# A change to a kernel

A Trainium2 kernel in raw Bass. Each change is traced through the code before it is run; then its result is given, and at the end why.

## The inputs

The reference program's inputs, by name, type and shape:

~~~text
x: float32 [8, 512, 512]
ctx_1024: float32 [8, 77, 512]
L0_xattn_Wq: float32 [512, 512]
L0_xattn_bq: float32 [512]
L0_xattn_Wk: float32 [512, 512]
L0_xattn_bk: float32 [512]
L0_xattn_Wv: float32 [512, 512]
L0_xattn_bv: float32 [512]
L0_xattn_Wo: float32 [512, 512]
L0_xattn_bo: float32 [512]
L0_ffn_ln1_weight: float32 [512]
L0_ffn_ln1_bias: float32 [512]
L0_ffn_ln2_weight: float32 [512]
L0_ffn_ln2_bias: float32 [512]
L0_ffn_qkv_weight: float32 [768, 512]
L0_ffn_proj_weight: float32 [512, 512]
L0_ffn_router_weight: float32 [512, 8]
L0_ffn_moe_w1: float32 [8, 512, 1024]
L0_ffn_moe_w2: float32 [8, 1024, 512]
~~~

## The kernel

This version passes the check below. Parts that the changes do not touch are left out, as marked.

~~~python
from contextlib import ExitStack
import concourse.bass as bass
from concourse import mybir
F32 = mybir.dt.float32
F32R = mybir.dt.float32r
I32 = mybir.dt.int32
F16 = mybir.dt.float16
ALU = mybir.AluOpType
ACT = mybir.ActivationFunctionType
X = mybir.AxisListType.X
P = 128
S = 8
L = 512
D = 512
KT = D // P
H = 16
DH = D // H
SK = 77
NKV = 4
HQ = H // NKV
QKV = D + 2 * NKV * DH
NC = L // P
NT = S * NC
N = S * L
E = 8
# ... lines 26 to 28 left out
BPE = CAP // P
NBLK = E * BPE
GB = 2
GPE = BPE // GB
NG = E * GPE
EPS = 1e-5
SCALE = float(DH) ** -0.5
MASKED = -2.0 ** 100
TB = 32
FX = 7
# ... lines 39 to 52 stand in the diff
    CONSTS += _n
CROSS = 27456
class At:
    def __init__(self, c, off, period=8):
# ... lines 57 to 59 left out
    def count(self, k, i=0):
        if isinstance(self.c, int):
            return k * (self.period * self.c + self.off) + i
        return self.c * (k * self.period) + (k * self.off + i)
    def turns(self, ring, k=16, i=0):
        return (self.c * (k * (self.period // ring))) + (k * (self.off // ring) + i)
    def within(self, n):
        return not isinstance(self.c, int) or 0 <= self.period * self.c + self.off < n
def need(engine, sem, value):
    if not isinstance(value, int) or value > 0:
        engine.wait_ge(sem, value)
def need_apart(engine, *waits):
    waits = [(sem, v if isinstance(v, int) else engine.to_reg(v)) for sem, v in waits]
    if not all(isinstance(v, int) for _, v in waits):
        engine.wait_ge(waits[0][0], 1)
    for sem, v in waits:
        need(engine, sem, v)
def bc(ap, axis, shape):
    return ap.unsqueeze(axis).to_broadcast(shape)
def build(nc, a, out):
# ... lines 80 to 84 left out
    with whole:
        def sem(name):
            return whole.enter_context(nc.semaphore(name))
        def keeper(stack):
            def sb(name, shape, dt=F32):
                return stack.enter_context(nc.sbuf_tensor(name, shape, dt))
            return sb
        sb = keeper(whole)
# ... lines 93 to 98 left out
        with lasting:
# ... lines 100 to 107 left out
            with scratch:
                choice = routing_buffers(keeper(scratch))
        main = ExitStack()
        with main:
            build_main(nc, a, x2d, mid, out2d, z2d, small, logits, tops, choice, rows, weights, groups, keeper(main), sem)
        experts = ExitStack()
        with experts:
            build_experts(nc, out2d, z2d, small, rows, weights, groups, keeper(experts), sem)
LP = 4
FF = LP + 10
STEPS = NT + FF + 6
EARLY_LOW = FF
KEY_BANKS = (6, 7, 0, 1, 2, 3, 4, 5)
# ... lines 121 to 138 stand in the diff
    jobs += [("z2t", ft, 0, 1), ("pv", tp, 0, 1), ("pj", fo, 0, 1)]
    return [job for job in jobs if job[1] is not None]
def own_bank(kind, t, j):
# ... lines 142 to 160 left out
        for kind, t, j, half in psum_jobs(i):
# ... lines 162 to 169 left out
def build_main(nc, a, x2d, mid, out2d, z2d, small, logits, tops, choice, row_table, weights, groups, sb, sem):
    ident, ln1w, ln1b, ln2w, ln2b, bq, bk, mask, blocks = (
# ... lines 172 to 174 left out
    wo = [sb("wo_hi", [P, KT, D], F32R), sb("wo_lo", [P, KT, D], F32R)]
# ... lines 176 to 180 left out
    xT = [sb("xT_hi", [P, KT, 2 * P], F32R), sb("xT_lo", [P, KT, 2 * P], F32R)]
    qT = sb("qT", [P, KT, 2 * P])
    pr = sb("pr", [P, 2, 4, 4, SK])
    pT = sb("pT", [SK, 4, 4, P])
# ... lines 185 to 190 left out
    expo = sb("expo", [P, 2])
    fx = sb("fx", [P, FX, D])
# ... lines 193 to 220 left out
    bnx, bnf, bnh = sb("bnx", [P, 6]), sb("bnf", [P, 6]), sb("bnh", [P, 6])
    mvx, mvf, mvh = sb("mvx", [P, 2, 2]), sb("mvf", [P, 2, 2]), sb("mvh", [P, 2, 2])
    wx, wf, wh = sb("wx", [P, 1]), sb("wf", [P, 2]), sb("wh", [P, 1])
    rx, shift_x, rf, rh = sb("rx", [P, 2]), sb("shift_x", [P, 2]), sb("rf", [P, 8, 2]), sb("rh", [P, 2])
    shift = sb("shift", [P, 8])
    gap, ex = sb("gap", [P, 1]), sb("ex", [P, 2])
# ... lines 227 to 231 left out
    with main_psum:
        ps = main_psum.enter_context(nc.psum_tensor("main_ps", [P, 8, 512], F32))
        small_in, wv_in, wq_in, wo_in, qkv_in, pj_in, bias_in, tok_in = (
            sem(n) for n in ("small_in", "wv_in", "wq_in", "wo_in", "qkv_in", "pj_in", "bias_in", "tok_in"))
        keys_in = [sem(f"keys_in{k}") for k in range(KT)]
        xa_in = [sem(f"xa_in{n}") for n in range(3)]
        xc_in = [sem(f"xc_in{n}") for n in range(2)]
        fx_in = [sem(f"fx_in{n}") for n in range(FX)]
        x2_out = [sem(f"x2_out{n}") for n in range(2)]
        z2_out = [sem(f"z2_out{n}") for n in range(4)]
        base_out = [sem(f"base_out{n}") for n in range(FX)]
        names = ("tok_done key_mm key_done val_mm val_done wq_hi wq_lo wo_hi wo_lo piece_hi piece_lo "
                 "stat_x rstd_x normed_x xt_mm xt_hi xt_lo q_mm q_evac s_mm shifted exp_done rec_done shared pt_mm "
                 "pt_evac pv_mm o_hi o_lo wo_mm bias_x x2_done stat_f rstd_f shift_f z_done zt_mm y_done z_hi z_lo "
# ... lines 246 to 252 stand in the diff
        read_out = {
            "key": lambda t, j: (s["key_done"], t + 1), "val": lambda t, j: (s["val_done"], t + 1),
            "pt": lambda t, j: (s["pt_evac"], 4 * t + j + 1), "xt": lambda t, j: (s["xt_lo"], t + 1),
            "zt": lambda t, j: (s["y_done"], 4 * t + 4), "o2": lambda t, j: (s["ao_done"], t + 1),
# ... lines 257 to 263 left out
        def bank(kind, t, j=0):
# ... lines 265 to 273 left out
        def link(engine, name, counter, instruction):
            counter[0] += 1
            instruction.then_inc(s[name], 1)
            engine.wait_ge(s[name], counter[0])
# ... lines 278 to 285 left out
        def weight_piece(i):
            n = i - 3
            if not 0 <= n < 8:
                return None
# ... lines 290 to 298 stand in the diff
        block = main_psum.enter_context(nc.Block())
        @block.sync
        def _(sp):
# ... lines 302 to 319 left out
            for i in range(STEPS):
# ... lines 321 to 343 left out
                if f is not None:
# ... lines 345 to 348 left out
                    for j in range(4):
                        sp.dma_start(fx[TB * j:TB * (j + 1), f % FX, :], block_rows(mid, f, j))\
                          .then_inc(fx_in[f % FX], 16)
                if i == LATE - 1:
                    sp.wait_ge(s["x2_done"], NT)
                    sp.dma_start(choice["consts"], a["routing_consts"]).then_inc(const_in, 16)
                    sp.dma_start(choice["product"][:, 0:3 * P], a["routing_orders"]).then_inc(const_in, 16)
                for j in FIRST_PIECES.get(i, ()):
                    sp.wait_ge(s["x2_done"], NT)
                    weights["load"](sp, 0, 0, 0, j)
            for f in range(NT - FX, NT):
                sp.wait_ge(base_out[f % FX], 64 * (f // FX + 1))
            for f in range(NT - 4, NT):
                sp.wait_ge(z2_out[f % 4], 64 * (f // 4 + 1))
        @block.gpsimd
        def _(pool):
            linked = [0]
# ... lines 366 to 373 stand in the diff
                    for half in range(2):
                        pool.wait_ge(s["rec_done"], 2 * t + half + 1)
                        shares = pr[:, t % 2, 2 * half:2 * half + 2, :, :].rearrange("p b g k -> p (b g) k")
                        pool.tensor_tensor(shares, shares, bc(rec[:, t % 2, 8 * half:8 * half + 8], 2, [P, 8, SK]),
                                           ALU.mult).then_inc(s["shared"], 1)
                f = tile(i, FF + 4)
                if f is not None:
                    pool.wait_ge(s["stat_h"], f + 1)
# ... lines 382 to 394 stand in the diff
                        .then_inc(s["wo_lo"], 1)
                f = tile(i, FF)
                if f is not None:
# ... lines 398 to 402 left out
                if f is not None:
# ... lines 404 to 406 left out
                    shape = [P, NKV, 4, DH]
                    pool.tensor_tensor(vbd[:, :, :, :],
                                       bc(vn[:, f % 2, :].rearrange("p (g d) -> p g d", g=NKV), 2, shape),
                                       blocks.unsqueeze(1).unsqueeze(3).to_broadcast(shape), ALU.mult)\
                        .then_inc(s["v_spread"], 1)
                t = tile(i, LP)
                if t is not None:
# ... lines 414 to 435 stand in the diff
                    later = ex[:, f % 2:f % 2 + 1]
                    link(pool, "pool_link", linked, pool.tensor_scalar(share_sum[:, :], later, 1.0, None, ALU.add))
                    link(pool, "pool_link", linked,
                         pool.tensor_tensor(share[:, 0:1], share_sum[:, :], expo2[:, :], ALU.pow))
# ... lines 440 to 443 left out
                    pool.tensor_scalar(h1[:, f % 4, D:ZW], same[:, :], share[:, 1:2], None, ALU.max)\
                        .then_inc(s["weighed"], 1)
                piece = weight_piece(i)
                if piece is not None:
                    n, raw, halves, _ = piece
# ... lines 449 to 453 left out
                if i == LATE:
                    pool.wait_ge(s["x2_done"], NT)
                    pool.memset(groups["xg"][:, :, :, :], 0.0).then_inc(s["xg_cleared"], 1)
                for j in FIRST_PIECES.get(i - 1, ()):
                    weights["low"](pool, 0, 0, j)
            pool.wait_ge(s["xg_cleared"], 1)
        @block.scalar
        def _(act):
            def norm_x(t):
                act.wait_ge(s["rstd_x"], t + 1)
                act.activation(xa[:, t % 3, :], xa[:, t % 3, :], ACT.Identity, bias=shift_x[:, t % 2:t % 2 + 1],
                               scale=rx[:, t % 2:t % 2 + 1]).then_inc(s["normed_x"], 1)
            for t in range(2):
# ... lines 467 to 472 stand in the diff
                    act.wait_ge(s["pv_mm"], t + 1)
                    need(act, s["wo_mm"], t)
                    act.activation(oT[0][:, :, :], parts(bank("pv", t)), ACT.Copy).then_inc(s["o_hi"], 1)
# ... lines 476 to 479 left out
            for i in range(STEPS):
                t = tile(i, 1)
                if t is not None:
                    act.wait_ge(s["xt_mm"], t + 1)
                    need(act, s["q_mm"], 2 * (t // 2))
                    act.activation(xT[0][:, :, (t % 2) * P:(t % 2 + 1) * P], parts(bank("xt", t)), ACT.Copy)\
                        .then_inc(s["xt_hi"], 1)
                if i == 2:
                    act.wait_ge(tok_in, 32)
                    act.activation(token_sel[:, :], x2[0:TB, 0, 0:P], ACT.Copy)
                    act.activation(token_mask[:, :], x2[0:TB, 1, :], ACT.Copy).then_inc(s["tok_done"], 1)
                    act.wait_ge(wo_in, 16)
                    act.activation(wo[0][:, :, :], ro, ACT.Copy).then_inc(s["wo_hi"], 1)
                t = tile(i, LP)
                if t is not None:
                    for j in range(4):
                        act.wait_ge(s["pt_mm"], 4 * t + j + 1)
                        need(act, s["pv_mm"], t)
# ... lines 498 to 503 stand in the diff
                    need(act, s["o2_mm"], f)
                    act.activation(p2T, parts(bank("p2t", f)), ACT.Copy).then_inc(s["p2t_evac"], 1)
                f = tile(i, FF)
                if f is not None:
# ... lines 508 to 510 left out
                    for k in range(KT):
                        act.activation(y[:, k, :], bank("zt", f)[:, k * P:(k + 1) * P], ACT.Identity,
                                       bias=ln1b[:, k:k + 1], scale=ln1w[:, k:k + 1]).then_inc(s["y_done"], 1)
                    act.wait_ge(s["y_done"], 4 * f + 4)
                    need(act, s["qkv_mm"], 2 * (f - 1))
                    act.activation(zT[f % 2][0][:, :, :], y, ACT.Copy).then_inc(s["z_hi"], 1)
# ... lines 517 to 529 left out
                if f is not None:
                    act.wait_ge(s["shift_f"], f + 1)
# ... lines 532 to 534 left out
                    act.activation(h1[:, f % 4, 0:D], fx[:, f % FX, :], ACT.Identity, bias=shift[:, f % 8:f % 8 + 1],
                                   scale=rf[:, f % 8, 1:2]).then_inc(s["h0_done"], 1)
                f = tile(i, FF + 2)
                if f is not None:
                    act.wait_ge(s["s2_sub"], f + 1)
                    act.activation(p2, p2, ACT.Exp, scale=SCALE).then_inc(s["exp2"], 1)
                f = tile(i, FF + 3)
                if f is not None:
                    act.wait_ge(s["ao_done"], f + 1)
                    need(act, s["pj_mm"], f)
# ... lines 545 to 556 stand in the diff
                    act.activation(logits[:, f, :], bank("lg", f)[:, 0:E], ACT.Copy).then_inc(s["lg_evac"], 1)
                f = tile(i, FF + 1)
                if f is not None:
                    act.wait_ge(s["qkv_mm"], 2 * f + 2)
                    need(act, s["v_spread"], f - 1)
                    act.activation(vn[:, f % 2, :], bank("qkv", f, 1)[:, P:2 * P], ACT.Copy).then_inc(s["v_kept"], 1)
# ... lines 563 to 566 left out
                if f is not None:
                    act.wait_ge(s["z2t_mm"], f + 1)
                    need(act, s["lg_mm"], f)
                    for k in range(KT):
                        act.activation(y2[:, k, :], bank("z2t", f)[:, k * P:(k + 1) * P], ACT.Identity,
                                       bias=ln2b[:, k:k + 1], scale=ln2w[:, k:k + 1]).then_inc(s["y2_done"], 1)
# ... lines 573 to 575 left out
                if f is not None:
                    act.wait_ge(s["gap"], f + 1)
                    need(act, s["weighed"], f - 1)
                    act.activation(ex[:, f % 2:f % 2 + 1], gap[:, :], ACT.Exp).then_inc(s["gap_exp"], 1)
                piece = weight_piece(i)
                if piece is not None:
                    n, raw, halves, arrived = piece
                    act.wait_ge(arrived, 16)
                    act.activation(halves[0], raw, ACT.Copy).then_inc(s["piece_hi"], 1)
# ... lines 585 to 610 stand in the diff
            def chained(instruction):
                link(dve, "dve_link", linked, instruction)
            def stats(src, bn, mv):
                chained(dve.bn_stats(bn[:, :], src))
                return dve.bn_aggr(mv, bn[:, :])
            def stats_x(t):
                dve.wait_ge(xa_in[t % 3], 16 * (t // 3 + 1))
                need(dve, s["stat_x"], t)
                need(dve, s["rstd_x"], t - 1)
                stats(xa[:, t % 3, :], bnx, mvx[:, t % 2, :]).then_inc(s["stat_x"], 1)
            first, equal, hot, rest = (choice[n] for n in ("first", "equal", "hot", "rest"))
            start, width = CONST_PLACES["ranks"]
            ranks = choice["consts"][:, start:start + width]
            def choose(n, a, b):
                shape = [P, b - a, E]
                ranked = bc(ranks, 1, shape)
                some = equal[:, 0:b - a, :]
                dve.wait_ge(s["consts_done"], 1)
# ... lines 629 to 637 left out
                dve.tensor_tensor(choice["both"][:, a:b, :], hot[:, 0, a:b, :], hot[:, 1, a:b, :], ALU.add)\
                   .then_inc(s["counted"], 1)
            def last_tile(t):
# ... lines 641 to 648 left out
                dve.tensor_tensor(choice["both"][:, t, :], hot[:, 0, t, :], hot[:, 1, t, :], ALU.add)\
                   .then_inc(s["counted"], 1)
            def find_slots():
                within, wi, ri, row, blk, over, base, block_start = (
# ... lines 653 to 656 left out
                dve.wait_ge(s["prefixed"], 1)
                chained(dve.tensor_tensor(product, hot, bc(places, 1, [P, 2, NT, E]), ALU.mult))
                chained(dve.tensor_reduce(within, product, X, ALU.add))
                dve.tensor_scalar(over, within, float(CAP), 1000.0, ALU.is_ge, ALU.mult)
# ... lines 661 to 668 stand in the diff
            def one_hots():
                row, blk, ramps, number = (choice[c] for c in ("row16", "blk", "ramps", "number"))
# ... lines 671 to 685 stand in the diff
                table = ps[:, place["table", 0, 0], 0:NBLK]
                empty, negative, token = (choice[c] for c in ("empty", "negative", "token"))
                dve.wait_ge(s["tabled"], 2 * NT // BATCH)
                dve.tensor_scalar(negative, table, 0.0, N / 2.0 - 1, ALU.is_lt, ALU.add)
# ... lines 690 to 698 left out
            def take_keys(first, end):
                for n in range(first, end):
                    m, h = divmod(n, 2)
                    dve.wait_ge(s["key_mm"], n + 1)
                    dve.tensor_scalar(kT[:, m, h * HC:(h + 1) * HC], bank("key", n)[:, 0:HC], bk[:, m:m + 1], None,
                                      ALU.add).then_inc(s["key_done"], 1)
            def low_halves(i):
# ... lines 706 to 711 left out
                if t is not None:
                    dve.wait_ge(s["xt_hi"], t + 1)
                    half = slice((t % 2) * P, (t % 2 + 1) * P)
# ... lines 715 to 726 stand in the diff
                if f is not None:
                    dve.wait_ge(s["h0_done"], f + 1)
                    dve.wait_ge(s["pj_mm"], f + 1)
                    dve.tensor_tensor(h1[:, f % 4, 0:D], bank("pj", f), h1[:, f % 4, 0:D], ALU.add)\
# ... lines 731 to 738 stand in the diff
                    dve.wait_ge(s["wo_mm"], t + 1)
                    dve.wait_ge(s["bias_x"], t + 1)
                    dve.wait_ge(s["tok_done"], 1)
# ... lines 742 to 747 stand in the diff
                    scores = bank("s2", f).rearrange("p (b k) -> p b k", b=16)
                    need(dve, s["p2t_mm"], f)
                    chained(dve.tensor_reduce(nm2[:, :], scores, X, ALU.max, negate=True))
                    dve.tensor_tensor(p2, scores, bc(nm2[:, :], 2, [P, 16, TB]), ALU.add).then_inc(s["s2_sub"], 1)
                f = tile(i, FF + 3)
                if f is not None:
                    dve.wait_ge(s["o2_mm"], f + 1)
                    need(dve, s["a_lo"], f)
                    dve.transpose(ao, bank("o2", f)).then_inc(s["ao_done"], 1)
# ... lines 757 to 791 left out
                if t is not None and t < S:
                    dve.wait_ge(s["val_mm"], t + 1)
                    dve.wait_ge(bias_in, 32)
                    dve.tensor_tensor(va[:, t, :, :], bank("val", t)[0:SK, :].rearrange("p (h d) -> p h d", h=H),
                                      bv.rearrange("p (h d) -> p h d", h=H), ALU.add).then_inc(s["val_done"], 1)
                f = tile(i, FF + 1)
                if f is not None:
# ... lines 799 to 801 left out
                    dve.transpose(hq, parts(bank("qkv", f, 0))).then_inc(s["q_turned"], 1)
# ... lines 803 to 808 left out
                f = tile(i, FF + 5)
                if f is not None:
                    dve.wait_ge(s["lg_evac"], f + 1)
# ... lines 812 to 824 stand in the diff
                    for half in range(2):
                        heads = slice(8 * half, 8 * half + 8)
                        dve.wait_ge(s["exp_done"], 2 * t + half + 1)
                        shares = pr[:, t % 2, 2 * half:2 * half + 2, :, :].rearrange("p b g k -> p (b g) k")
# ... lines 829 to 831 left out
                if f is not None:
                    dve.wait_ge(s["rstd_f"], f + 1)
                    dve.wait_ge(s["val_mm"], S)
                    need(dve, s["zt_mm"], f)
                    dve.tensor_scalar(z, fx[:, f % FX, :], mvf[:, f % 2, 0:1], rf[:, f % 8, 0:1],
                                      ALU.subtract, ALU.mult).then_inc(s["z_done"], 1)
# ... lines 838 to 842 left out
        def _(pe):
            def transposes(kind, t, src):
                bank_free(pe, kind, t)
# ... lines 846 to 857 stand in the diff
                    if f + 1 < NT:
                        pe.matmul(places[:, f + 1:NT, :], same_seq, bc(both, 1, [P, NT - 1 - f, E]), start=False,
                                  stop=False)
                    last = pe.matmul(places[:, f, :], ahead, both, start=False, stop=f == NT - 1)
                return last
# ... lines 863 to 871 left out
            for i in range(STEPS):
                tx, tq, tp, tw = tile(i, 1), tile(i, 2), tile(i, LP), tile(i, LP + 1)
                fz, fq, fs, fo, ft, fr = (tile(i, FF + n) for n in range(6))
                if tx is not None:
                    pe.wait_ge(s["normed_x"], tx + 1)
# ... lines 877 to 969 left out
                if tp is not None:
                    pe.wait_ge(s["pt_evac"], 4 * tp + 4)
                    need(pe, s["val_done"], min(tp + 1, S))
                    bank_free(pe, "pv", tp)
                    for g in range(4):
                        for b in range(4):
                            last = pe.matmul(bank("pv", tp)[b * DH:(b + 1) * DH, g * P:(g + 1) * P],
                                             va[:, tp % S, 4 * g + b, :], pT[:, b, g, :], start=True, stop=True)
                    last.then_inc(s["pv_mm"], 1)
                if fo is not None:
                    pe.wait_ge(s["a_lo"], fo + 1)
# ... lines 981 to 995 stand in the diff
                                     stop=b == 2 * NT // BATCH - 1 and n == BATCH - 1)
# ... lines 997 to 1005 stand in the diff
               "negative": sb("negative", [P, NBLK]), "token": sb("token", [P, NBLK])}
    for name in ("first", "within", "row", "over", "base", "block_start"):
        buffers[name] = sb(name, [P, 2, NT])
# ... lines 1009 to 1012 left out
PER = 2 * GPE
TURN = (2, 3, 1, 4, 0)
def table_col(g, b):
    e, turn = divmod(g.s, GPE)
    at = At(g.c, g.off - turn + TURN[turn], PER)
    return at.count(GB, b)
def expert_weights(a, sb, sem):
# ... lines 1020 to 1022 left out
    raw_in = [sem(f"raw_in{i}") for i in range(2)]
    s = {n: sem("e_" + n) for n in ("w_hi", "w_lo", "fc1_mm", "fc2_mm")}
# ... lines 1025 to 1031 left out
        last = At(c, GPE * p - GPE - 1, PER)
# ... lines 1033 to 1060 left out
def build_experts(nc, out2d, z2d, small, rows_table, weights, groups, sb, sem):
    ident, ln2w, ln2b = small["ident"], small["ln2w"], small["ln2b"]
# ... lines 1063 to 1066 left out
    xg, yk, gl, og = (groups[n] for n in ("xg", "yk", "gl", "og"))
    xT = [[sb(f"gT_{p}{h}", [P, KT, GB * P], F32R) for h in range(2)] for p in range(2)]
# ... lines 1069 to 1072 left out
    with ExitStack() as st:
        pT = st.enter_context(nc.psum_tensor("gather_ps", [P, GB, 512], F32))
        pH = st.enter_context(nc.psum_tensor("hidden_ps", [P, 4, 512], F32))
        pY = st.enter_context(nc.psum_tensor("expert_ps", [P, GB, 512], F32))
# ... lines 1077 to 1083 stand in the diff
                step(0, i)
            with engine.Fori(1, NG // PER) as c:
                for i in range(PER):
# ... lines 1087 to 1094 left out
        def _(sp):
# ... lines 1096 to 1101 left out
        def weights_free(engine, c, p, j):
# ... lines 1103 to 1105 left out
            if j < 4:
                engine.wait_ge(s["fc1_mm"], last.count(4, 4))
            else:
                engine.wait_ge(s["fc2_mm"], last.count(GB, GB))
        def split_pieces(c, i):
# ... lines 1111 to 1113 left out
            at = (0, 2, 4, 6, 7, 8)
            return [(c, p, j) for j in range(at[g], at[g + 1])]
        @block.gpsimd
        def _(pool):
            def rows(g, k):
                return bass.IndirectOffsetOnAxis(ap=idx[:, g.s, k:k + 1], axis=0)
            def step(c, i):
                g = At(c, i - 3, PER)
                if g.within(NG):
                    pool.tensor_copy(idx[:, g.s, :], rows_table[:, bass.ds(table_col(g, 0), GB)])\
                        .then_inc(s["copied"], 1)
                    need_apart(pool, (s["copied"], g.count(1, 1)), (s["share_kept"], g.count(1, -1)))
# ... lines 1126 to 1132 stand in the diff
                if g.within(NG):
                    need_apart(pool, (s["summed"], g.count(GB, GB)))
                    for k in range(GB):
                        pool.indirect_dma_start(out=out2d[:, :], out_offset=rows(g, k), in_=og[:, k, :],
                                                in_offset=None, bounds_check=N - 1, oob_is_err=False,
                                                compute_op=ALU.add).then_inc(s["scattered"], 16)
# ... lines 1139 to 1141 left out
        def _(act):
            def step(c, i):
                g = At(c, i - 6, PER)
                if g.within(NG):
                    for q in range(4):
                        act.wait_ge(s["fc1_mm"], g.count(4, q + 1))
                        need(act, s["h_lo"], g.count(4, q - 1))
                        act.activation(gl[:, q % 2, :], pH[:, q, :], ACT.Gelu_apprx_tanh)
                        need(act, s["fc2_mm"], g.count(GB, -GB))
                        act.activation(hT[g.s % 2][0][:, 2 * q:2 * q + 2, :].rearrange("p f n -> p (f n)"), pH[:, q, :],
                                       ACT.Gelu_apprx_tanh).then_inc(s["gelu"], 1)
# ... lines 1153 to 1161 stand in the diff
        @block.vector
        def _(dve):
            def step(c, i):
                g = At(c, i - 6, PER)
                if g.within(NG):
                    par = g.s % 2
                    for q in range(4):
                        dve.wait_ge(s["gelu"], g.count(4, q + 1))
# ... lines 1170 to 1174 left out
                if g.within(NG):
                    dve.wait_ge(s["xt_mm"], g.count(1, 1))
                    dve.tensor_scalar(kept[:, g.s, :], xg[:, g.s % 2, :, expert_column(g)], 1.0, None, ALU.mult)\
                       .then_inc(s["share_kept"], 1)
                    for k in range(KT + 1):
                        if k < KT:
                            need(dve, s["xt_lo"], g.count(KT, k - 1))
                            dve.tensor_scalar(yk[:, k % 2, :].rearrange("p (b n) -> p b n", b=GB),
                                              pT[:, :, k * P:(k + 1) * P], ln2w[:, k:k + 1], ln2b[:, k:k + 1],
# ... lines 1184 to 1189 stand in the diff
                if g.within(NG):
                    for k in range(GB):
                        dve.wait_ge(s["fc2_mm"], g.count(GB, k + 1))
                        need(dve, s["scattered"], g.count(32))
                        dve.wait_ge(s["share_kept"], g.count(1, 1))
# ... lines 1195 to 1200 left out
        def _(pe):
            def first_row(g):
                return pe.value_load(rows_table[0:1, bass.ds(table_col(g, 0), 1)], min_val=0, max_val=2 * N)
            def step(c, i):
                g = At(c, i - 6, PER)
                if g.within(NG):
                    row = first_row(g)
# ... lines 1208 to 1210 left out
                    pe.wait_ge(s["xt_lo"], g.count(KT, KT))
# ... lines 1212 to 1221 left out
                            last.then_inc(s["fc1_mm"], 1)
                    with pe.Else():
                        need(pe, s["gelu"], g.count(4))
# ... lines 1225 to 1233 stand in the diff
                    last.then_inc(s["xt_mm"], 1)
                g = At(c, i - 7, PER)
                if g.within(NG):
                    row = first_row(g)
# ... lines 1238 to 1241 left out
                    pe.wait_ge(s["h_lo"], g.count(4, 4))
# ... lines 1243 to 1259 left out
def constants(np):
# ... lines 1261 to 1265 left out
    number = seq[:, None] * L + place[:, None] + np.arange(NT)[None, :] * 16 - N // 2
    number = number + (number >= 0)
    return {
# ... lines 1269 to 1271 left out
        "token_sel": np.tile(np.eye(TB, dtype=f32), (1, 4)),
        "token_mask": np.tile(np.where(allowed, 0.0, MASKED).astype(f32), (1, 16)),
        "routing_orders": np.concatenate(
# ... lines 1275 to 1281 stand in the diff
    import numpy as np
    import concourse.bacc as bacc
    from concourse.bass_utils import run_bass_kernel_spmd
# ... lines 1285 to 1309 left out
~~~

## The check

Each version is built for the chip and then run in the instruction-level simulator with its race detector on. The run must end, and the outputs must be finite and agree with the reference within bounds. A version can fail by a data race, a semaphore race, a deadlock, NaN or inf, wrong values, a read of memory that it has not written, or a refusal by the build. The simulator fills memory that was never written with NaN and refuses most reads of bytes that still belong to an earlier tile.

## Change 1, to the kernel above

~~~diff
--- before.py
+++ after.py
@@ -39,14 +39,13 @@
 HUGE = -3e38
 ZW = D + E
 BATCH = 8
-BY_ACT = 2
 SMALL_WIDTHS = (("bk", KT), ("bq", KT), ("ln1w", KT), ("ln1b", KT), ("ln2w", KT), ("ln2b", KT), ("wr", KT * E),
                 ("ident", P), ("mask", SK), ("blocks", 4))
 SMALL_PLACES, SMALL = {}, 0
 for _name, _n in SMALL_WIDTHS:
     SMALL_PLACES[_name] = (SMALL, _n)
     SMALL += _n
-CONST_WIDTHS = (("ranks", E), ("number", NT), ("one", 1), ("ramp", P))
+CONST_WIDTHS = (("ranks", E), ("number", NT), ("ramp", P))
 CONST_PLACES, CONSTS = {}, 0
 for _name, _n in CONST_WIDTHS:
     CONST_PLACES[_name] = (CONSTS, _n)
@@ -121,18 +120,18 @@
 LATE = NT + LP + 2
 FIRST_PIECES = {LATE: (0,), LATE + 2: (1,), LATE + 4: (2,), LATE + 6: (3,), LATE + 8: (4,), LATE + 9: (5,),
                 LATE + 10: (6,), LATE + 11: (7,)}
-CHOICES = ((STEPS - 4, 0, 28), (STEPS - 2, 28, 31), (STEPS, 31, 32))
+CHOICES = ((STEPS - 6, 0, 27), (STEPS - 2, 27, 31), (STEPS, 31, 32))
+COUNTS = {STEPS - 5: (0, 7, 1), STEPS - 4: (7, 15, 1), STEPS - 3: (15, 27, 1), STEPS - 1: (27, 31, 2)}
 PASSES = ((0, 0), (0, 1), (1, 0))
 def tile(i, lag):
     return i - lag if 0 <= i - lag < NT else None
 def psum_jobs(i):
     tx, tq, tp, tw = tile(i, 1), tile(i, 2), tile(i, LP), tile(i, LP + 1)
     fz, fq, fs, fo, ft, fr = (tile(i, FF + n) for n in range(6))
-    free = 1 if i < FF else 0
-    jobs = [("xt", tx, 0, free)] + [("pt", tp, j, free) for j in range(4)] + [("p2t", fo, 0, 0), ("zt", fz, 0, 0)]
+    jobs = [("xt", tx, 0, 1)] + [("pt", tp, j, 0) for j in range(4)] + [("p2t", fo, 0, 0), ("zt", fz, 0, 0)]
     if i % 2 == 0:
         jobs += [("q", tq, 0, 0), ("q", tq, 1, 0)]
-    jobs += [("wo", tw, 0, free), ("s2", fs, 0, 1), ("o2", fo, 0, 1), ("s", tq, 0, 0), ("qkv", fq, 0, 1),
+    jobs += [("wo", tw, 0, 0), ("s2", fs, 0, 1), ("o2", fo, 0, 1), ("s", tq, 0, 0), ("qkv", fq, 0, 1),
              ("lg", fr, 0, 1), ("qkv", fq, 1, 1)]
     if tq is not None and tq < S:
         jobs += [("val", tq, 0, 1)]
@@ -246,7 +245,7 @@
                  "qkv_mm q_turned k_turned v_kept v_spread s2_mm s2_sub exp2 rec2_done shared2 p2t_mm p2t_evac "
                  "o2_mm ao_done a_hi a_lo pj_mm h0_done h1_done stat_h rstd_h z2_done base_done z2t_mm y2_done "
                  "lg_mm lg_evac cleared dve_link pool_link "
-                 "consts_done counted gap gap_exp weighed prefixed found blks act_rows hots tabled xg_cleared dist").split()
+                 "consts_done counted gap gap_exp weighed prefixed blks hots tabled xg_cleared").split()
         s = {n: sem(n) for n in names}
         const_in = sem("const_in")
         place, ousted = psum_plan()
@@ -290,9 +289,9 @@
             if n < 4:
                 return n, rqkv[:, n, :], [w[:, n, :] for w in wqkv], qkv_in
             return n, rpj[:, n - 4, :], [w[:, n - 4, :] for w in wpj], pj_in
-        def chosen(i, lag):
+        def chosen(i):
             for n, (at, first_tile, end) in enumerate(CHOICES):
-                if at + lag == i:
+                if at == i:
                     return n, first_tile, end
             return None
         HC = S * SK // 2
@@ -366,8 +365,26 @@
             def power(dst, var, work):
                 link(pool, "pool_link", linked, pool.tensor_scalar(work, var, EPS, None, ALU.add))
                 return pool.tensor_tensor(dst, work, expo[:, 0:1], ALU.pow)
+            def factors(i):
+                f = tile(i, FF - 1)
+                if f is not None:
+                    pool.wait_ge(s["stat_f"], f + 1)
+                    var = mvf[:, f % 2, 1:2]
+                    pool.tensor_scalar(wf[:, 0:1], var, 1.0 + EPS, EPS * EPS, ALU.mult, ALU.add)
+                    link(pool, "pool_link", linked, pool.tensor_scalar(wf[:, 1:2], var, EPS, None, ALU.add))
+                    need(pool, s["h0_done"], f - 7)
+                    pool.tensor_tensor(rf[:, f % 8, :], wf[:, :], expo[:, :], ALU.pow).then_inc(s["rstd_f"], 1)
+                    pool.wait_ge(s["rstd_f"], f + 1)
+                    pool.tensor_scalar(shift[:, f % 8:f % 8 + 1], mvf[:, f % 2, 0:1], rf[:, f % 8, 1:2], -1.0,
+                                       ALU.mult, ALU.mult).then_inc(s["shift_f"], 1)
             link(pool, "pool_link", linked, pool.memset(expo[:, :], -0.5))
             link(pool, "pool_link", linked, pool.memset(expo2[:, :], -1.0))
+            for t in range(2):
+                pool.wait_ge(s["stat_x"], t + 1)
+                need(pool, s["normed_x"], t - 1)
+                link(pool, "pool_link", linked, power(rx[:, t % 2:t % 2 + 1], mvx[:, t % 2, 1:2], wx[:, :]))
+                pool.tensor_scalar(shift_x[:, t % 2:t % 2 + 1], mvx[:, t % 2, 0:1], rx[:, t % 2:t % 2 + 1], -1.0,
+                                   ALU.mult, ALU.mult).then_inc(s["rstd_x"], 1)
             for i in range(STEPS):
                 t = tile(i, LP - 1)
                 if t is not None:
@@ -382,13 +399,8 @@
                     power(rh[:, f % 2:f % 2 + 1], mvh[:, f % 2, 1:2], wh[:, :]).then_inc(s["rstd_h"], 1)
                     pool.tensor_tensor(fx[:, f % FX, :], fx[:, f % FX, :], h1[:, f % 4, 0:D], ALU.add)\
                         .then_inc(s["base_done"], 1)
-                t = tile(i, 0)
-                if t is not None:
-                    pool.wait_ge(s["stat_x"], t + 1)
-                    need(pool, s["normed_x"], t - 1)
-                    link(pool, "pool_link", linked, power(rx[:, t % 2:t % 2 + 1], mvx[:, t % 2, 1:2], wx[:, :]))
-                    pool.tensor_scalar(shift_x[:, t % 2:t % 2 + 1], mvx[:, t % 2, 0:1], rx[:, t % 2:t % 2 + 1], -1.0,
-                                       ALU.mult, ALU.mult).then_inc(s["rstd_x"], 1)
+                if i > LATE:
+                    factors(i)
                 if i == 2:
                     pool.wait_ge(s["wo_hi"], 1)
                     pool.tensor_tensor(wo[1][:, :, :], ro, wo[0][:, :, :].bitcast(F32), ALU.subtract)\
@@ -414,22 +426,20 @@
                     pool.wait_ge(bias_in, 32)
                     pool.wait_ge(xc_in[t % 2], 16 * (t // 2 + 1))
                     pool.tensor_tensor(xc[:, t % 2, :], xc[:, t % 2, :], bo[:, :], ALU.add).then_inc(s["bias_x"], 1)
+                t = tile(i, -1)
+                if t is not None and t > 1:
+                    pool.wait_ge(s["stat_x"], t + 1)
+                    need(pool, s["normed_x"], t - 1)
+                    link(pool, "pool_link", linked, power(rx[:, t % 2:t % 2 + 1], mvx[:, t % 2, 1:2], wx[:, :]))
+                    pool.tensor_scalar(shift_x[:, t % 2:t % 2 + 1], mvx[:, t % 2, 0:1], rx[:, t % 2:t % 2 + 1], -1.0,
+                                       ALU.mult, ALU.mult).then_inc(s["rstd_x"], 1)
                 f = tile(i, FF + 2)
                 if f is not None:
                     pool.wait_ge(s["rec2_done"], f + 1)
                     pool.tensor_tensor(p2, p2, bc(rec2[:, f % 2, :], 2, [P, 16, TB]), ALU.mult)\
                         .then_inc(s["shared2"], 1)
-                f = tile(i, FF - 1)
-                if f is not None:
-                    pool.wait_ge(s["stat_f"], f + 1)
-                    var = mvf[:, f % 2, 1:2]
-                    pool.tensor_scalar(wf[:, 0:1], var, 1.0 + EPS, EPS * EPS, ALU.mult, ALU.add)
-                    link(pool, "pool_link", linked, pool.tensor_scalar(wf[:, 1:2], var, EPS, None, ALU.add))
-                    need(pool, s["h0_done"], f - 7)
-                    pool.tensor_tensor(rf[:, f % 8, :], wf[:, :], expo[:, :], ALU.pow).then_inc(s["rstd_f"], 1)
-                    pool.wait_ge(s["rstd_f"], f + 1)
-                    pool.tensor_scalar(shift[:, f % 8:f % 8 + 1], mvf[:, f % 2, 0:1], rf[:, f % 8, 1:2], -1.0,
-                                       ALU.mult, ALU.mult).then_inc(s["shift_f"], 1)
+                if i <= LATE:
+                    factors(i)
                 f = tile(i, FF + 5)
                 if f is not None:
                     pool.wait_ge(s["gap_exp"], f + 1)
@@ -467,6 +477,13 @@
                 norm_x(t)
             act.wait_ge(wq_in, 16)
             act.activation(wq[0][:, :, :], rq, ACT.Copy).then_inc(s["wq_hi"], 1)
+            def exponentials(i):
+                t = tile(i, 2)
+                if t is not None:
+                    for half in range(2):
+                        act.wait_ge(s["shifted"], 2 * t + half + 1)
+                        shares = pr[:, t % 2, 2 * half:2 * half + 2, :, :]
+                        act.activation(shares, shares, ACT.Exp, scale=SCALE).then_inc(s["exp_done"], 1)
             def high_halves(i):
                 t = tile(i, LP)
                 if t is not None:
@@ -498,6 +515,8 @@
                         act.activation(pT[:, j, :, :],
                                        bank("pt", t, j)[0:SK, :].rearrange("p (g n) -> p g n", g=4),
                                        ACT.Copy).then_inc(s["pt_evac"], 1)
+                if 0 < i <= FF:
+                    exponentials(i - 1)
                 f = tile(i, FF + 3)
                 if f is not None:
                     act.wait_ge(s["p2t_mm"], f + 1)
@@ -545,12 +564,8 @@
                     act.activation(aT[0][:, :, :], parts(ao), ACT.Copy).then_inc(s["a_hi"], 1)
                 if i < FF:
                     high_halves(i)
-                t = tile(i, 2)
-                if t is not None:
-                    for half in range(2):
-                        act.wait_ge(s["shifted"], 2 * t + half + 1)
-                        shares = pr[:, t % 2, 2 * half:2 * half + 2, :, :]
-                        act.activation(shares, shares, ACT.Exp, scale=SCALE).then_inc(s["exp_done"], 1)
+                if i >= FF:
+                    exponentials(i)
                 f = tile(i, FF + 5)
                 if f is not None:
                     act.wait_ge(s["lg_mm"], f + 1)
@@ -585,26 +600,11 @@
                 if i == LATE:
                     act.wait_ge(const_in, 32)
                     act.activation(choice["orders"], choice["product"][:, 0:3 * P], ACT.Copy)
-                    act.activation(choice["ramp"], choice["consts"][:, CONSTS - P:CONSTS], ACT.Copy)
                     act.activation(choice["ramps"], bc(choice["consts"][:, CONSTS - P:CONSTS], 2, [P, P, BATCH]), ACT.Copy)
                     act.activation(choice["number"], choice["consts"][:, E:E + NT], ACT.Copy)\
                         .then_inc(s["consts_done"], 1)
                 for j in FIRST_PIECES.get(i - 1, ()):
                     weights["high"](act, 0, 0, j)
-            act.wait_ge(s["found"], 1)
-            for b in range(2 * NT // BATCH):
-                k, part_no = divmod(b, NT // BATCH)
-                distance = choice["distance"][:, b % 2, :, :]
-                need(act, s["act_rows"], b - 1)
-                for n in range(BY_ACT):
-                    t = part_no * BATCH + n
-                    last = act.activation(distance[:, n, :], choice["ramp"], ACT.Abs, bias=choice["row"][:, k, t:t + 1],
-                                          scale=-1.0)
-                last.then_inc(s["dist"], 1)
-                act.wait_ge(s["dist"], b + 1)
-                need(act, s["tabled"], b - 1)
-                act.activation(choice["hot_row"][:, b % 2, :, 0:BY_ACT].rearrange("p r n -> p n r"), distance, ACT.Relu,
-                               bias=choice["consts"][:, E + NT:E + NT + 1], scale=-1.0).then_inc(s["act_rows"], 1)
         @block.vector
         def _(dve):
             linked = [0]
@@ -661,8 +661,7 @@
                 chained(dve.tensor_copy(wi, within))
                 chained(dve.tensor_scalar(ri, wi, P - 1, None, ALU.bitwise_and))
                 dve.tensor_tensor(base, base, over, ALU.add)
-                dve.tensor_copy(row, ri).then_inc(s["found"], 1)
-                dve.wait_ge(s["found"], 1)
+                chained(dve.tensor_copy(row, ri))
                 dve.tensor_copy(choice["row16"], ri)
                 chained(dve.tensor_tensor(block_start, within, row, ALU.subtract))
                 chained(dve.scalar_tensor_tensor(blk, block_start, 1.0 / P, base, ALU.mult, ALU.add))
@@ -671,15 +670,14 @@
                 for b in range(2 * NT // BATCH):
                     k, part_no = divmod(b, NT // BATCH)
                     tiles = slice(part_no * BATCH, (part_no + 1) * BATCH)
-                    rest_tiles = slice(part_no * BATCH + BY_ACT, (part_no + 1) * BATCH)
-                    shape, shape_rows = [P, NBLK, BATCH], [P, P, BATCH - BY_ACT]
+                    shape, shape_rows = [P, NBLK, BATCH], [P, P, BATCH]
                     is_blk, hot_blk = choice["is_blk"][:, b % 2, :, :], choice["hot_blk"][:, b % 2, :, :]
                     need(dve, s["hots"], b - 1)
                     dve.tensor_tensor(is_blk, ramps[:, 0:NBLK, :], bc(blk[:, k, tiles], 1, shape),
                                       ALU.is_equal).then_inc(s["blks"], 1)
                     need(dve, s["tabled"], b - 1)
-                    dve.tensor_tensor(choice["hot_row"][:, b % 2, :, BY_ACT:BATCH], ramps[:, :, BY_ACT:BATCH],
-                                      bc(row[:, k, rest_tiles], 1, shape_rows), ALU.is_equal)
+                    dve.tensor_tensor(choice["hot_row"][:, b % 2, :, :], ramps,
+                                      bc(row[:, k, tiles], 1, shape_rows), ALU.is_equal)
                     dve.wait_ge(s["blks"], b + 1)
                     dve.tensor_tensor(hot_blk, is_blk, bc(number[:, tiles], 1, shape), ALU.mult).then_inc(s["hots"], 1)
             def write_rows():
@@ -715,12 +713,18 @@
                     dve.tensor_tensor(xT[1][:, :, half], parts(bank("xt", t)), xT[0][:, :, half].bitcast(F32),
                                       ALU.subtract).then_inc(s["xt_lo"], 1)
             take_keys(0, 6)
+            def stats_f(i):
+                f = tile(i, FF - 1)
+                if f is not None:
+                    dve.wait_ge(fx_in[f % FX], 64 * (f // FX + 1))
+                    need(dve, s["shift_f"], f - 1)
+                    stats(fx[:, f % FX, :], bnf, mvf[:, f % 2, :]).then_inc(s["stat_f"], 1)
             for i in range(STEPS):
                 if i == 2:
                     take_keys(6, 8)
                 if i == 0 or i > EARLY_LOW:
                     low_halves(i)
-                batch = chosen(i, 0)
+                batch = chosen(i)
                 if batch is not None:
                     choose(*batch)
                 f = tile(i, FF + 4)
@@ -731,8 +735,8 @@
                        .then_inc(s["h1_done"], 1)
                     dve.wait_ge(s["h1_done"], f + 1)
                     stats(h1[:, f % 4, 0:D], bnh, mvh[:, f % 2, :]).then_inc(s["stat_h"], 1)
-                t = tile(i, 0)
-                if t is not None and t > 1:
+                t = tile(i, -1)
+                if t is not None and i > EARLY_LOW:
                     stats_x(t)
                 t = tile(i, LP + 1)
                 if t is not None:
@@ -742,6 +746,8 @@
                     need(dve, x2_out[t % 2], 16 * (t // 2))
                     dve.tensor_tensor(x2[:, t % 2, :], bank("wo", t), xc[:, t % 2, :], ALU.add)\
                        .then_inc(s["x2_done"], 1)
+                if i > LATE:
+                    stats_f(i)
                 f = tile(i, FF + 2)
                 if f is not None:
                     dve.wait_ge(s["s2_mm"], f + 1)
@@ -812,13 +818,13 @@
                     chained(dve.max(tops[:, f, :], logits[:, f, :]))
                     need(dve, s["gap_exp"], f)
                     dve.tensor_tensor(gap[:, :], tops[:, f, 1:2], tops[:, f, 0:1], ALU.subtract).then_inc(s["gap"], 1)
-                f = tile(i, FF - 1)
-                if f is not None:
-                    dve.wait_ge(fx_in[f % FX], 64 * (f // FX + 1))
-                    need(dve, s["shift_f"], f - 1)
-                    stats(fx[:, f % FX, :], bnf, mvf[:, f % 2, :]).then_inc(s["stat_f"], 1)
+                if i <= LATE:
+                    stats_f(i)
                 if i < EARLY_LOW:
                     low_halves(i + 1)
+                t = tile(i, -1)
+                if t is not None and 0 < i <= EARLY_LOW:
+                    stats_x(t)
                 t = tile(i, 2)
                 if t is not None:
                     need(dve, s["shared"], 2 * (t - 1))
@@ -846,12 +852,12 @@
                 for k in range(KT):
                     last = pe.transpose(bank(kind, t)[:, k * P:(k + 1) * P], src[:, k * P:(k + 1) * P], ident)
                 return last
-            def count_places(n, a, b):
+            def count_places(a, b, batches):
                 ahead, same_seq, lower_seq = (choice["orders"][:, m * P:(m + 1) * P] for m in range(3))
                 places = ps[:, place["place", 0, 0], 0:NT * E].rearrange("p (t e) -> p t e", e=E)
-                if n == 0:
+                if a == 0:
                     bank_free(pe, "place", 0)
-                pe.wait_ge(s["counted"], n + 1)
+                pe.wait_ge(s["counted"], batches)
                 for f in range(a, b):
                     both = choice["both"][:, f, :]
                     pe.matmul(places, lower_seq, bc(both, 1, [P, NT, E]), start=f == 0, stop=False)
@@ -981,15 +987,13 @@
                     bank_free(pe, "pj", fo)
                     split_matmuls(pe, bank("pj", fo), lambda h, k: aT[h][:, k, :], lambda h, k: wpj[h][:, k, :])\
                         .then_inc(s["pj_mm"], 1)
-                batch = chosen(i, 1)
-                if batch is not None:
-                    count_places(*batch)
-            count_places(len(CHOICES) - 1, *CHOICES[-1][1:]).then_inc(s["prefixed"], 1)
+                if i in COUNTS:
+                    count_places(*COUNTS[i])
+            count_places(NT - 1, NT, len(CHOICES)).then_inc(s["prefixed"], 1)
             for old, t_old, j_old in ousted["table", 0, 0]:
                 pe.wait_ge(*read_out[old](t_old, j_old))
             for b in range(2 * NT // BATCH):
                 pe.wait_ge(s["hots"], b + 1)
-                pe.wait_ge(s["act_rows"], b + 1)
                 for n in range(BATCH):
                     last = pe.matmul(ps[:, place["table", 0, 0], 0:NBLK], choice["hot_row"][:, b % 2, :, n],
                                      choice["hot_blk"][:, b % 2, :, n], start=b == 0 and n == 0,
@@ -997,9 +1001,9 @@
                 last.then_inc(s["tabled"], 1)
 def routing_buffers(sb):
     buffers = {"consts": sb("consts", [P, CONSTS]), "orders": sb("orders", [P, 3 * P], F16),
-               "ramp": sb("ramp", [P, P], F16), "ramps": sb("ramps", [P, P, BATCH], F16), "number": sb("number16", [P, NT], F16),
+               "ramps": sb("ramps", [P, P, BATCH], F16), "number": sb("number16", [P, NT], F16),
                "row16": sb("row16", [P, 2, NT], F16), "blk": sb("blk", [P, 2, NT], F16), "both": sb("both", [P, NT, E], F16),
-               "distance": sb("distance", [P, 2, BY_ACT, P], F16), "hot_row": sb("hot_row", [P, 2, P, BATCH], F16),
+               "hot_row": sb("hot_row", [P, 2, P, BATCH], F16),
                "is_blk": sb("is_blk", [P, 2, NBLK, BATCH], F16), "hot_blk": sb("hot_blk", [P, 2, NBLK, BATCH], F16),
                "equal": sb("equal", [P, NT, E]), "hot": sb("hot", [P, 2, NT, E]), "rest": sb("rest", [P, NT, E]),
                "product": sb("product", [P, 2 * NT * E]), "empty": sb("empty", [P, NBLK]),
@@ -1077,7 +1081,7 @@
         names = ("copied scattered xt_mm share_kept yk_done xt_hi xt_lo gelu h_lo "
                  "summed").split()
         s = {**weights["counts"], **{n: sem("e_" + n) for n in names}}
-        gathered = [sem(f"e_gathered{i}") for i in range(2)]
+        gathered = [[sem(f"e_gathered{i}_{k}") for k in range(GB)] for i in range(2)]
         block = st.enter_context(nc.Block())
         def pipeline(engine, step):
             for i in range(PER):
@@ -1126,7 +1130,7 @@
                     for k in range(GB):
                         pool.indirect_dma_start(out=xg[:, g.s % 2, k, :], out_offset=None, in_=z2d[:, :],
                                                 in_offset=rows(g, k), bounds_check=N - 1,
-                                                oob_is_err=False).then_inc(gathered[g.s % 2], 16)
+                                                oob_is_err=False).then_inc(gathered[g.s % 2][k], 16)
                 for piece in split_pieces(c, i):
                     low(pool, *piece)
                 g = At(c, i - 7, PER)
@@ -1153,9 +1157,11 @@
                 g = At(c, i - 4, PER)
                 if g.within(NG):
                     for k in range(KT):
-                        act.wait_ge(s["yk_done"], g.count(KT, k + 1))
+                        act.wait_ge(s["xt_mm"], g.count(1, 1))
                         need(act, s["fc1_mm"], g.count(4, -4))
-                        act.activation(xT[g.s % 2][0][:, k, :], yk[:, k % 2, :], ACT.Copy).then_inc(s["xt_hi"], 1)
+                        act.activation(xT[g.s % 2][0][:, k, :].rearrange("p (b n) -> p b n", b=GB),
+                                       pT[:, :, k * P:(k + 1) * P], ACT.Identity, bias=ln2b[:, k:k + 1],
+                                       scale=ln2w[:, k:k + 1]).then_inc(s["xt_hi"], 1)
                 for piece in split_pieces(c, i):
                     high(act, *piece)
             pipeline(act, step)
@@ -1184,6 +1190,7 @@
                                               ALU.mult, ALU.add).then_inc(s["yk_done"], 1)
                         if k > 0:
                             dve.wait_ge(s["xt_hi"], g.count(KT, k))
+                            dve.wait_ge(s["yk_done"], g.count(KT, k))
                             dve.tensor_tensor(xT[g.s % 2][1][:, k - 1, :], yk[:, (k - 1) % 2, :],
                                               xT[g.s % 2][0][:, k - 1, :].bitcast(F32), ALU.subtract).then_inc(s["xt_lo"], 1)
                 g = At(c, i - 7, PER)
@@ -1225,9 +1232,10 @@
                         pe.sem_inc(s["fc1_mm"], 4)
                 g = At(c, i - 4, PER)
                 if g.within(NG):
-                    pe.wait_ge(gathered[g.s % 2], g.turns(2, 32, 32))
                     need(pe, s["yk_done"], g.count(KT))
+                    need(pe, s["xt_hi"], g.count(KT))
                     for k in range(GB):
+                        pe.wait_ge(gathered[g.s % 2][k], g.turns(2, 16, 16))
                         for m in range(KT):
                             last = pe.transpose(pT[:, k, m * P:(m + 1) * P], xg[:, g.s % 2, k, m * P:(m + 1) * P],
                                                 ident[:, :])
@@ -1275,7 +1283,7 @@
             [((seq[:, None] == seq[None, :]) & (place[:, None] < place[None, :])), seq[:, None] == seq[None, :],
              seq[:, None] < seq[None, :]], axis=1).astype(f32),
         "routing_consts": np.concatenate(
-            [np.tile(E - np.arange(E), (P, 1)), number, np.ones((P, 1)),
+            [np.tile(E - np.arange(E), (P, 1)), number,
              np.tile(np.arange(P), (P, 1))], axis=1).astype(f32),
     }
 def kernel(**inputs):
~~~

### Trace

1. The diff in order.
- Constants: `BY_ACT` and const column "one" go; CONSTS goes from 169 to 168.
- `CHOICES` is re-split and `COUNTS` is new; `psum_jobs` changes its last flags for xt, pt and wo.
- Semaphores found, act_rows and dist are dropped; `chosen` loses its lag.
- Pool: `factors(i)` becomes a function with two call sites; x statistics for t=0,1 move before the loop, and the rest run at `tile(i, -1)`.
- ACT: `exponentials` is delayed one step for i <= FF; the ramp copy and the tail that built part of `hot_row` are removed.
- DVE: `row` is chained, `hot_row` is written whole, and `stats_f` and `stats_x` move.
- PE: `count_places(a, b, batches)` is called through COUNTS, and the act_rows wait goes.
- Buffers: ramp and distance are removed.
- Experts: `gathered` becomes 2x2 semaphores; ACT reads `pT` instead of `yk`; DVE gains a yk_done wait; PE gains an xt_hi wait.

2. Numbers: NT=32, LP=4, FF=14, STEPS=52, LATE=38, EARLY_LOW=14.

3. Constants. The new layout is ranks 0:8, number 8:40, ramp 40:168. ACT reads `E:E + NT` and `CONSTS - P:CONSTS`, and the host concatenates 8+32+128 columns. These match. The only printed readers of "one" and `ramp` are in the deleted blocks.

4. Does `choose` run before its tiles are ready? `dve.max(tops[:, f, :], ...)` runs at i=19+f. At i=46 the batch is 0..26, and f=26 was done at i=45. At i=50 the batch is 27..31 exclusive, and f=30 was done at i=49. Tile 31 is finished at i=50 and handled after the loop. `counted` therefore becomes 1, 2, 3. COUNTS gives 47:(0,7,1), 48:(7,15,1), 49:(15,27,1), 51:(27,31,2), and the tail gives (31,32,3). The intervals cover 0..31 once, with `start=f == 0` only on the first matmul and `stop` on the last.

5. The place bank is now claimed at PE step 47 instead of 49. Could a later job write it, or could `bank_free(pe, "place", 0)` wait for a read that needs PE step 48 or later? Steps 48 to 50 still run p2t, o2, pj, z2t and lg. The plan and `bank_free` are in left-out lines, so the assignment cannot be formed. No printed line puts a late job in that bank, so this stays an unproved risk. The changed flags for xt, pt and wo have the same limit.

6. x statistics coverage. Pool handles t=0,1 before the loop, then `t > 1` at i=t-1, covering 2..31. DVE runs t=2..15 at the end of steps 1..14 and t=16..31 early in steps 15..30. At i=31, `tile(31, -1)` is None. The DVE calls for tiles 0 and 1 lie in left-out lines; the old loop also started at t > 1. For slots, `need(dve, s["rstd_x"], t - 1)` frees mvx slot t%2 after Pool finished t-2, and `need(pool, s["normed_x"], t - 1)` guards rx and shift_x.

7. Can the delayed exponentials form a cycle? At DVE step 5, the reciprocal for t=3 waits exp_done, now made in ACT step 6. ACT step 6 first does xt_hi of tile 5 and pt_evac of tile 2. The pt matmuls for tile 2 need shared(2), from Pool step 5, which needs rec_done from DVE step 4. The xt bank's reader, `low_halves(6)`, is issued in DVE step 5 before the reciprocal. Shifted for t=3 comes from DVE step 5, while its issue lines are partly unseen. Pool step 5 later waits stat_x(6), from the end of DVE step 5 and before the reciprocal. No cycle appears in printed lines. Coverage: ACT steps 1..14 call exponentials(0..13), and step 14 also calls exponentials(14). Every tile appears once and in order, with tile 11 then 12 at step 14.

8. `stats_f` and `factors` at i > 38. f=26 is at i=39, and both engines switch together, so each f is visited once. fx slot 26%7 needs base of f=19, done by Pool at step 37. `need(dve, s["shift_f"], f - 1)` still protects mvf. Pool's early factors wait for stat_f, which DVE now produces earlier in the same step. That order holds.

9. Routing tail. With ACT gone, `hot_row[:, b % 2, :, :]` is [P, 128, 8], and `ramps` is [P, P, 8], so the shapes match. `need(dve, s["tabled"], b - 1)` frees the slot: b=2 needs tabled 1, b=7 needs 6. PE waits hots b+1, incremented by a later DVE instruction than the `hot_row` write. The Trainium skill states that the VectorE queue is strict FIFO, and that the next op starts only when the pipe empties or, if not held, earlier; the increment sits on an op that itself waits for blks. `found` is replaced by the chained link on `row`, so `block_start` reads a completed value.

10. Scratch buffers. Removing ramp (256 bytes), distance (1024 bytes) and one const column shrinks the set; nothing grows. First writes at LATE still follow `act.wait_ge(s["x2_done"]...)`-style waits, and `choose` still waits consts_done.

11. Gather semaphores. TURN has five entries, which suggests GPE=5 and PER=10. `turns(2, 16, 16)` gives 16 for group 0, 16 for group 1 and 32 for group 2 on its slot; in the loop c adds 80 per trip, which is five uses. Each (slot, k) semaphore gets one +16 per use. Reuse waits share_kept of g-2, which follows xt_mm. The split lets PE wait 16 for each k without the ambiguity of two DMAs filling one count.

12. Expert `pT`. ACT waits `xt_mm >= g+1` and reads both banks of `pT` from PSUM, which is legal for it; `ln2b` and `ln2w` slices are per-partition operands. PE's refill is guarded by `need(pe, s["xt_hi"], g.count(KT))`: group 1 needs 4, meaning all ACT reads are over. DVE's reads are covered by yk_done. DVE's subtraction waits both xt_hi and yk_done for k. `yk` slot reuse waits xt_lo. `xT` reuse still waits fc1_mm on ACT, and DVE's low half follows xt_hi. The high part comes from an fma and `yk` from multiply then add; the subtraction absorbs the small rounding difference.

13. Do ACT and DVE meet in one bank? Both start on `pT[:, :, k * P:(k + 1) * P]` after the same xt_mm with nothing between them. The Trainium skill, on PSUM, says that two engines in one bank and quadrant collide on hardware, reads against reads included. This is a true chip hazard. Both accesses are reads, so they change no bytes and a race over values does not arise; whether the detector reports two reads as a bank conflict cannot be settled from the printed code.

14. Weighing. No certain fault is found in values, counts or slots. The riskiest new access is ACT's read of `pT` beside DVE's; its write hazard is closed by `need(pe, s["xt_hi"], g.count(KT))`, while the read pair is open to a conflict report. Second is a deadlock from the earlier place bank. The forecast is a pass, with a data race report as the main alternative.

Verdict before the run: it passes the check (chance of passing: 62 in 100).

### Result

The version failed with a data race.

~~~text
PsumBankConflict: PSUM bank conflict (core 0): Activation READ(gather_ps) and the earlier DVE READ(gather_ps) both use PSUM bank 0, partitions 0-31, and nothing orders them: the earlier instruction is DVE instruction #1122 and engine Activation is only synchronized with DVE instructions through #1117.
Prior Instruction I-15159 : DVE TensorScalarPtr out=[dt.float32@yk_set+256:[[512, 128], [1, 256]]] in=[dt.float32@gather_ps_set+128:[[1024, 128], [512, 2], [1, 128]], dt.float32@small_set+17:[[265, 128], [1, 1]], dt.float32@small_set+21:[[265, 128], [1, 1]]] op0=AluOpType.mult reverse0=False op1=AluOpType.add reverse1=False apply_transpose=False is_tensor_scalar_addr=False is_scalar_tensor_tensor=False is_tensor_tensor_scan=False negate_second_output=False  update:S[e_yk_done]++1
Current Instruction I-14318 : ACT Activation wait:S[e_xt_mm]>=1 out=[dt.float32r@gT_00_set:[[1024, 128], [1, 256]]] in=[dt.float32@gather_ps_set:[[1024, 128], [512, 2], [1, 128]], dt.float32@small_set+20:[[265, 128], [1, 1]], dt.float32@small_set+16:[[265, 128], [1, 1]], 0] func=ActivationFunctionType.Identity  update:S[e_xt_hi]++1
~~~

## Why change 1 failed

Another version passed the same check. Against the failing version:

~~~diff
--- before.py
+++ after.py
@@ -1157,11 +1157,9 @@
                 g = At(c, i - 4, PER)
                 if g.within(NG):
                     for k in range(KT):
-                        act.wait_ge(s["xt_mm"], g.count(1, 1))
+                        act.wait_ge(s["yk_done"], g.count(KT, k + 1))
                         need(act, s["fc1_mm"], g.count(4, -4))
-                        act.activation(xT[g.s % 2][0][:, k, :].rearrange("p (b n) -> p b n", b=GB),
-                                       pT[:, :, k * P:(k + 1) * P], ACT.Identity, bias=ln2b[:, k:k + 1],
-                                       scale=ln2w[:, k:k + 1]).then_inc(s["xt_hi"], 1)
+                        act.activation(xT[g.s % 2][0][:, k, :], yk[:, k % 2, :], ACT.Copy).then_inc(s["xt_hi"], 1)
                 for piece in split_pieces(c, i):
                     high(act, *piece)
             pipeline(act, step)
@@ -1190,7 +1188,6 @@
                                               ALU.mult, ALU.add).then_inc(s["yk_done"], 1)
                         if k > 0:
                             dve.wait_ge(s["xt_hi"], g.count(KT, k))
-                            dve.wait_ge(s["yk_done"], g.count(KT, k))
                             dve.tensor_tensor(xT[g.s % 2][1][:, k - 1, :], yk[:, (k - 1) % 2, :],
                                               xT[g.s % 2][0][:, k - 1, :].bitcast(F32), ALU.subtract).then_inc(s["xt_lo"], 1)
                 g = At(c, i - 7, PER)
@@ -1233,7 +1230,6 @@
                 g = At(c, i - 4, PER)
                 if g.within(NG):
                     need(pe, s["yk_done"], g.count(KT))
-                    need(pe, s["xt_hi"], g.count(KT))
                     for k in range(GB):
                         pe.wait_ge(gathered[g.s % 2][k], g.turns(2, 16, 16))
                         for m in range(KT):
~~~

After the PE's `xt_mm` increment, two engines read `pT` with nothing between them. ACT's new wait is `act.wait_ge(s["xt_mm"], g.count(1, 1))`, and DVE's is `dve.wait_ge(s["xt_mm"], g.count(1, 1))`. For group 0 both pass at 1. DVE's k=0 and k=1 conversions wait for nothing from ACT: `need(dve, s["xt_lo"], g.count(KT, k - 1))` has value -1, then 0, and the `xt_hi` wait comes only after the k=1 read.

The message names that pair: I-15159 is DVE's k=1 read (`gather_ps_set+128`, output `yk_set+256`), and I-14318 is ACT's k=0 read into `gT_00_set`. Different columns do not help: both patterns cover both banks, and the reported overlap is bank 0, partitions 0-31.

The repair makes ACT wait `yk_done` and copy `yk[:, k % 2, :]` from SBUF, so in the printed step only DVE reads `pT`. That cures the pair rather than silencing the check.

The deciding rule, in the message and the Trainium skill's PSUM page, is that two engines may not use one bank and quadrant unordered. A chip could be harmed too where the two reads overlap in time: that page measured ScalarE-read against VectorE-read raising `PSUM_COLLISION` (status 1004), colliding readers mostly getting wrong data. This kernel on a chip was not run.

The trace in hindsight. Step 13 quoted the right operand, `pT[:, :, k * P:(k + 1) * P]`, and the right rule, then let it go on "Both accesses are reads, so they change no bytes". The PSUM page denies that comfort: colliding reads mostly return wrong data. Step 13 also held that a report "cannot be settled", yet the run reported the pair as a PSUM bank conflict, which counted as a data race. Running the k loop by hand would have shown DVE's first two reads free of any wait on ACT. Step 14 did rank this pair as the riskiest access, but it found no certain fault and forecast a pass where it should have forecast this report.

For `pT`, step 12 cleared only the PE's refill, not the ACT and DVE pair.

Step 10 misplaced a wait: at `LATE`, ACT waits `const_in`, and the printed `x2_done` waits there belong to SP and Pool. Step 9 leans on queue order; no fault was reported there.

The suspected deadlock from the earlier place bank has its `COUNTS` lines unchanged in the passing version, which ended.

To carry over. When a change moves an engine's read from an SBUF copy to the PSUM tile that another engine also reads, look for a wait between the two readers for each bank and quadrant. Two reads of disjoint columns still conflict.
